# A change to a kernel

A Trainium2 kernel in raw Bass. Each change is traced through the code before it is run; then its result is given, and at the end why.

## The inputs

From the reference program:

~~~python
kernel_name = 'mk_seq_preln_d1_jaxref_r8_9b32d2'
_drawn_inputs = setup_inputs
def setup_inputs(seed: int=0):
    np.random.seed(seed)
    _w = jnp.asarray
    def _L0_attn_setup():
        import jax, jax.numpy as jnp
        import numpy as np
        B, S, E = (2, 256, 256)
        H, KVH, D = (32, 8, 64)
        ROPE_THETA = 10000.0
        def apply_rope(t, pos):
            d = t.shape[-1]
            half = d // 2
            inv_freq = 1.0 / ROPE_THETA ** (jnp.arange(half, dtype=jnp.float32) / half)
            ang = pos[:, None].astype(jnp.float32) * inv_freq[None, :]
            cos = jnp.cos(ang)[None, None]
            sin = jnp.sin(ang)[None, None]
            t1, t2 = (t[..., :half], t[..., half:])
            return jnp.concatenate([t1 * cos - t2 * sin, t1 * sin + t2 * cos], axis=-1).astype(t.dtype)
        key = jax.random.key(seed)
        ks = jax.random.split(key, 5)
        sc = 1.0 / np.sqrt(E)
        return {'x': jax.random.normal(ks[0], (B, S, E), jnp.float32), 'Wq': jax.random.normal(ks[1], (E, H * D), jnp.float32) * sc, 'Wk': jax.random.normal(ks[2], (E, KVH * D), jnp.float32) * sc, 'Wv': jax.random.normal(ks[3], (E, KVH * D), jnp.float32) * sc, 'Wo': jax.random.normal(ks[4], (H * D, E), jnp.float32) * sc}
    _L0_attn_in = _L0_attn_setup()
    def _L0_ffn_setup():
        import jax, jax.numpy as jnp
        import numpy as np
        EPS = 1e-07
        def per_token_quant_int8(x, eps=EPS):
            absmax = jnp.max(jnp.abs(x), axis=-1, keepdims=True)
            scale = jnp.maximum(absmax, eps) / 127.0
            q = jnp.clip(jnp.round(x / scale), -128, 127).astype(jnp.int8)
            return (q, scale)
        key = jax.random.key(seed)
        k1, k2, k3, k4 = jax.random.split(key, 4)
        B, S, IN, OUT = (4, 512, 256, 256)
        x = jax.random.normal(k1, (B, S, IN), dtype=jnp.float32)
        weight = jax.random.randint(k2, (OUT, IN), -127, 128, dtype=jnp.int32).astype(jnp.int8)
        w_scale = jax.random.uniform(k3, (OUT, 1), dtype=jnp.float32) * 0.01 + 0.0001
        bias = jax.random.normal(k4, (OUT,), dtype=jnp.float32)
        return {'x': x, 'weight': weight, 'w_scale': w_scale, 'bias': bias}
    _L0_ffn_in = _L0_ffn_setup()
    _d = {'L0_attn_x': _L0_attn_in['x'], 'L0_attn_Wq': _L0_attn_in['Wq'], 'L0_attn_Wk': _L0_attn_in['Wk'], 'L0_attn_Wv': _L0_attn_in['Wv'], 'L0_attn_Wo': _L0_attn_in['Wo'], 'L0_ffn_weight': _L0_ffn_in['weight'], 'L0_ffn_w_scale': _L0_ffn_in['w_scale'], 'L0_ffn_bias': _L0_ffn_in['bias']}
    _x0 = _d['L0_attn_x']
    _d['L0_attn_x'] = jax.random.normal(jax.random.fold_in(jax.random.key(seed), 1), (4, 512, 256), dtype=_x0.dtype)
    del _x0
    return _d
def setup_inputs(seed=0):
    import zlib
    import numpy as np
    out = dict(_drawn_inputs(seed))
    spreads = {}
    factors = {}
    for name, (base, spread) in spreads.items():
        noise = np.random.default_rng([zlib.crc32(name.encode()), seed]).standard_normal(out[name].shape)
        drawn = base * np.exp(spread * noise) if base else spread * noise
        out[name] = jnp.asarray(drawn.astype(out[name].dtype))
    for name, factor in factors.items():
        out[name] = (out[name] * factor).astype(out[name].dtype)
    return out
~~~

## The kernel

This version passes the check below. Parts that the changes do not touch are left out, as marked.

~~~python
import numpy as np
import concourse.bass as bass
from concourse import mybir
from contextlib import ExitStack
BATCH, SEQ, EMB = 4, 512, 256
HEADS, KV_HEADS, HEAD_DIM = 32, 8, 64
GROUP_HEADS = HEADS // KV_HEADS
LN_EPS, QUANT_EPS, QUANT_MAX = 1e-5, 1e-7, 127.0
P = 128
TOK_TILES = BATCH * SEQ // P
Q_TILES = SEQ // P
K_TILES = EMB // P
STEPS = BATCH * KV_HEADS
UNITS = Q_TILES * GROUP_HEADS
PROJ_TILES = 3
KEYS = 2
GROUP_COLS = (GROUP_HEADS + 2) * HEAD_DIM
QUERY_TILES = (0, 3, 2, 1)
SCORE_GROUPS = ((0, (0, 1, 2, 3)), (1, (0,)), (1, (1,)), (1, (2,)), (1, (3,)),
                (2, (0,)), (2, (1,)), (2, (2,)), (2, (3,)), (3, (0, 1)), (3, (2, 3)))
BLOCKS = tuple((v, k) for v in range(Q_TILES) for k in range(QUERY_TILES[v] + 1))
FIRST_BLOCK = tuple(BLOCKS.index((v, 0)) for v in range(Q_TILES))
SCORE_BANKS, TURN_BANKS, PROBS, TURNED = 3, 2, 5, 4
# ... lines 24 to 28 left out
PROB_SCALE = 2.0 ** 14
VALUE_SCALE = 2.0 ** 10
EXPONENT_BITS = 0x7F800000
LEAST_SUM = 1e-30
ROUND_MAGIC = 1.5 * 2.0 ** 23
# ... lines 34 to 41 stand in the diff
                         cos_table: bass.AP, sin_table: bass.AP, out: bass.AP):
    f32, f32r, bf16, f16 = mybir.dt.float32, mybir.dt.float32r, mybir.dt.bfloat16, mybir.dt.float16
    ALU, ACT, AX = mybir.AluOpType, mybir.ActivationFunctionType, mybir.AxisListType
    x_tiles = x.rearrange("b (i p) e -> p (b i) e", p=P)
    out_tiles = out.rearrange("b (i p) e -> p (b i) e", p=P)
    ctx = ExitStack()
    with ctx:
        def sb(name, shape, dt):
            return ctx.enter_context(nc.sbuf_tensor(name, shape, dt))
        def pb(name):
            return ctx.enter_context(nc.psum_tensor(name, [P, 512], f32))
        def sem(name):
            return ctx.enter_context(nc.semaphore(name))
        ident = sb("ident", [P, P], f32)
# ... lines 56 to 61 stand in the diff
        sin = sb("sin", [P, SEQ], f32)
        resid = sb("resid", [P, TOK_TILES, EMB], f32)
        xT = sb("xT", [P, 2, K_TILES, TOK_TILES * P], f32r)
        value = sb("value", [P, 2, TOK_TILES, KV_HEADS * HEAD_DIM], f16)
        wo = sb("wo", [P, 2, HEADS * HEAD_DIM // P, EMB], f32r)
        wv = sb("wv", [P, 2, K_TILES, KV_HEADS * HEAD_DIM], f32r)
        wg_raw = [sb(f"wg_raw{n}", [P, K_TILES, GROUP_COLS], f32) for n in range(2)]
        wg = [sb(f"wg{n}", [P, 2, K_TILES, GROUP_COLS], f32r) for n in range(2)]
        qT = [sb(f"qT{n}", [P, GROUP_HEADS, SEQ], f32r) for n in range(2)]
        kT = [sb(f"kT{n}", [P, 2, SEQ], f32r) for n in range(2)]
        raw = [sb(f"raw{n}", [P, SEQ], f32)[:, :] for n in range(PROJ_TILES)]
        swp = [sb(f"swp{n}", [P, SEQ], f32)[:, :] for n in range(PROJ_TILES)]
# ... lines 74 to 84 left out
        stats = sb("stats", [P, TOK_TILES, 6], f32)
        mean_var = sb("mean_var", [P, TOK_TILES, 2], f32)
        ve = sb("ve", [P, TOK_TILES], f32)
        root_t = sb("root_t", [P, TOK_TILES], f32)
        tmp = sb("tmp", [P, TOK_TILES], f32)
        rstd = sb("rstd", [P, TOK_TILES], f32)
        fw_raw = o_norm[:, 0:K_TILES * EMB // 4].rearrange("p (k n) -> p k n", k=K_TILES).bitcast(mybir.dt.int32)
        fw_b = sb("fw_b", [P, K_TILES, EMB], bf16)
        fwT = sb("fwT", [P, K_TILES, EMB], bf16)
        fscale = sb("fscale", [P, EMB], f32)
        fbias = sb("fbias", [P, EMB], f32)
        in_scale = sb("in_scale", [P, TOK_TILES], f32)
        in_inv = sb("in_inv", [P, TOK_TILES], f32)
        turned_half = [[probT[n][:, a, :, :].rearrange("p h n -> p (h n)") for a in range(2)] for n in range(TURNED)]
# ... lines 99 to 111 stand in the diff
        x_bank = pb("x_bank")
        s4_bank = s_bank + [ot_bank]
        const_zeroed, const_ready = sem("const_zeroed"), sem("const_ready")
        x_loaded, wv_loaded = [sem(f"x_loaded{b}") for b in range(BATCH)], sem("wv_loaded")
        wo_loaded = [sem(f"wo_loaded{n}") for n in range(WO_STAGES)]
        tables_loaded, ffn_loaded = sem("tables_loaded"), sem("ffn_loaded")
        wg_loaded = [sem(f"wg_loaded{n}") for n in range(2)]
        wv_hi, wv_lo, wo_hi, wo_lo = sem("wv_hi"), sem("wv_lo"), sem("wo_hi"), sem("wo_lo")
        wg_hi, wg_lo = sem("wg_hi"), sem("wg_lo")
        stats_done, aggr_done, ln_step, root_done = sem("stats_done"), sem("aggr_done"), sem("ln_step"), sem("root_done")
        xn_ready, xn_turned, xT_hi, xT_lo = sem("xn_ready"), sem("xn_turned"), sem("xT_hi"), sem("xT_lo")
        v_done, v_hi, v_lo = sem("v_done"), sem("v_hi"), sem("v_lo")
        wv_step, wv_summed, pow_spread, pow_kept = sem("wv_step"), sem("wv_summed"), sem("pow_spread"), sem("pow_kept")
        proj_done, raw_kept = sem("proj_done"), sem("raw_kept")
        swapped = [sem(f"swapped{n}") for n in range(PROJ_TILES)]
        rope_first, rope_second, rope_done, hi_kept, lo_kept = sem("rope_first"), sem("rope_second"), sem("rope_done"), sem("hi_kept"), sem("lo_kept")
        q_placed = [sem(f"q_placed{n}") for n in range(2)]
        scores_done, max_done, exp_done = sem("scores_done"), sem("max_done"), sem("exp_done")
        turned, probT_hi, probT_lo, pv_done = sem("turned"), sem("probT_hi"), sem("probT_lo"), sem("pv_done")
# ... lines 131 to 140 stand in the diff
        def group_no(s, a):
            return s * len(SCORE_GROUPS) + a
# ... lines 143 to 146 left out
        def part_no(s, v):
            return s * Q_TILES + v
        def units_through(G):
            s, a = G // len(SCORE_GROUPS), G % len(SCORE_GROUPS)
            v, heads = SCORE_GROUPS[a]
# ... lines 152 to 157 stand in the diff
                sp.dma_start(raw[k][:, :], w_value[k * P:(k + 1) * P, :]).then_inc(wv_loaded, 16)
            for b in range(BATCH):
                sp.dma_start(resid[:, b * Q_TILES:(b + 1) * Q_TILES, :],
                             x_tiles[:, b * Q_TILES:(b + 1) * Q_TILES, :]).then_inc(x_loaded[b], 16)
            sp.dma_start(cos[:, :], cos_table).then_inc(tables_loaded, 16)
            sp.dma_start(sin[:, :], sin_table).then_inc(tables_loaded, 16)
            sp.dma_start(fw_raw[:, :, :], ffn_weight.rearrange("(t p) k -> p t k", p=P)).then_inc(ffn_loaded, 16)
            sp.dma_start(fscale[:, :], ffn_scale.rearrange("n o -> o n").partition_broadcast(P)).then_inc(ffn_loaded, 16)
            sp.dma_start(fbias[:, :], ffn_bias.rearrange("(o n) -> o n", o=1).partition_broadcast(P)).then_inc(ffn_loaded, 16)
# ... lines 167 to 180 left out
            def place_queries(s, j):
                if not inside(s):
                    return
                sp.wait_ge(lo_kept, tile_no(s, j) + 1)
                if s == 1:
                    sp.wait_ge(q_placed[1 - j], 64)
                    sp.wait_ge(q_placed[j], 64)
                q_hi, q_lo = query_parts(s, j)
                for a in range(2):
                    h = 2 * j + a
# ... lines 191 to 196 stand in the diff
            place_queries(0, 1)
            swap_halves(1, 0)
            swap_halves(1, 1)
            for s in range(STEPS):
                swap_halves(s + 1, 2)
# ... lines 202 to 211 stand in the diff
            def load_group_weights(s):
                if not inside(s):
# ... lines 214 to 216 left out
                nc.gpsimd.dma_start(wg_raw[s % 2][:, :, :],
                                    w_group[s % KV_HEADS:s % KV_HEADS + 1, :, :].rearrange("o (k p) n -> p (o k) n", p=P))\
# ... lines 219 to 221 left out
            nc.gpsimd.memset(ones[:, :], 1.0).then_inc(const_ready, 1)
            nc.gpsimd.memset(ident[:, :], 0.0).then_inc(const_zeroed, 1)
# ... lines 224 to 229 stand in the diff
                                        pattern=[[-1, P]], channel_multiplier=1).then_inc(const_ready, 1)
            nc.gpsimd.affine_select(out=mask[:, :], in_=mask[:, :], compare_op=ALU.is_ge, fill=MASKED, base=0,
                                    pattern=[[-1, P]], channel_multiplier=1).then_inc(const_ready, 1)
# ... lines 233 to 280 left out
            split_group_weights(2)
            load_group_weights(4)
# ... lines 283 to 289 stand in the diff
                rotate_sum(s + 1, 1)
                rotate_first(s + 1, KEYS)
# ... lines 292 to 316 stand in the diff
                pe.wait_ge(xn_ready, t + 1)
                if t >= 4:
                    pe.wait_ge(xT_lo, t - 3)
                for k in range(K_TILES):
                    last = nc.tensor.transpose(s4_bank[t % 4][:, k * P:(k + 1) * P],
                                               xn[t % 2][:, k * P:(k + 1) * P], ident[:, :])
                last.then_inc(xn_turned, 1)
            def split_product(out_ap, left, right, n):
                for k in range(n):
                    for a, b in ((HI, HI), (HI, LO), (LO, HI)):
                        last = nc.tensor.matmul(out_ap, left(a, k), right(b, k),
# ... lines 328 to 340 left out
            def take_x_bank(evacuated, count):
                if x_bank_free[0] is not None:
                    pe.wait_ge(*x_bank_free[0])
                x_bank_free[0] = (evacuated, count)
            def project(s, j):
                if not inside(s):
                    return
                b, w = s // KV_HEADS, wg[s % 2]
                cols = slice(j * P, (j + 1) * P)
                if j == 0:
                    pe.wait_ge(wg_lo, s + 1)
                take_x_bank(raw_kept, tile_no(s, j) + 1)
# ... lines 353 to 359 stand in the diff
            last.then_inc(wv_summed, 1)
            pe.wait_ge(wv_step, K_TILES + 2)
            for g in range(KV_HEADS):
                for a in range(2):
                    last = nc.tensor.matmul(x_bank[HEAD_DIM * a:HEAD_DIM * (a + 1), g:g + 1],
                                            wv_pow[:, g * HEAD_DIM:(g + 1) * HEAD_DIM], ident[:, 0:1],
                                            start=True, stop=True)
            last.then_inc(pow_spread, 1)
# ... lines 368 to 378 left out
            for n in range(K_TILES):
                for k in range(K_TILES):
                    last = nc.tensor.transpose(o_bank[:, :].bitcast(bf16)[:, k * EMB + n * P:k * EMB + (n + 1) * P],
                                               fw_b[:, n, k * P:(k + 1) * P], ident_b[:, :])
            last.then_inc(fw_turned, 1)
            def scores(s, a):
                if not inside(s):
                    return
                G = group_no(s, a)
# ... lines 388 to 396 left out
                for at, h in enumerate(heads):
# ... lines 398 to 400 left out
                    last = nc.tensor.matmul(bank[:, i * P:n], ident_b[:, :], mask[:, :], start=False, stop=True)
                last.then_inc(scores_done, 1)
            def turn(s, t):
                if not inside(s):
                    return
                B = block_no(s, t)
# ... lines 407 to 409 left out
                for h in range(GROUP_HEADS):
                    last = nc.tensor.transpose(t_bank[B % TURN_BANKS][:, h * P:(h + 1) * P], prob[:, B % PROBS, h, :], ident[:, :])
                last.then_inc(turned, 1)
            def attend(s, t):
                if not inside(s):
                    return
                B, b, g = block_no(s, t), s // KV_HEADS, s % KV_HEADS
                v, k = BLOCKS[t]
                pe.wait_ge(probT_lo, B + 1)
                if k == 0 and part_no(s, v):
                    pe.wait_ge(o_normed, part_no(s, v))
                for h in range(GROUP_HEADS):
                    for a, c in ((HI, HI), (HI, LO), (LO, HI)):
                        last = nc.tensor.matmul(o_bank[:, h * HEAD_DIM:(h + 1) * HEAD_DIM], probT[B % TURNED][:, a, h, :],
                                                value[:, c, b * Q_TILES + k, g * HEAD_DIM:(g + 1) * HEAD_DIM],
# ... lines 425 to 437 stand in the diff
            def out_product(s, v):
                if not inside(s):
                    return
                g, J = s % KV_HEADS, part_no(s, v)
                pe.wait_ge(oT_lo, J + 1)
                if J == 0:
                    pe.wait_ge(wo_lo, WO_CHUNKS)
                take_x_bank(resid_added, J + 1)
# ... lines 446 to 455 left out
            for s in range(STEPS + 1):
# ... lines 457 to 462 left out
                turn(s, 1)
                attend(s, 0)
# ... lines 465 to 473 stand in the diff
                scores(s, 10)
                turn(s, 5)
# ... lines 476 to 493 left out
                attend(s, 9)
                scores(s + 1, 1)
# ... lines 496 to 522 stand in the diff
                act.wait_ge(wv_step, K_TILES + 4 + k)
                nc.scalar.activation(wv[:, HI, k, :], raw[k][:, :], ACT.Copy).then_inc(wv_hi, 1)
            def keep_value(t):
                act.wait_ge(v_done, t + 1)
                nc.scalar.activation(value[:, HI, t, :], t_bank[t % 2][:, :], ACT.Copy).then_inc(v_hi, 1)
# ... lines 528 to 533 left out
            def root(n, tiles):
                act.wait_ge(ln_step, n * (LN_STEPS + 1) + 1)
                nc.scalar.activation(root_t[:, tiles], ve[:, tiles], ACT.Sqrt).then_inc(root_done, 1)
            def keep_raw(s, j):
# ... lines 538 to 543 left out
                nc.scalar.activation(raw[j][:, :], x_bank[:, :], ACT.Copy,
                                     scale=(1.0 if j == KEYS else HEAD_DIM ** -0.5)).then_inc(raw_kept, 1)
# ... lines 546 to 569 left out
                    keep_high(0, HIGH_FIRST[t])
            keep_value(TOK_TILES - 1)
# ... lines 572 to 577 stand in the diff
                a = [n for n, (w, heads) in enumerate(SCORE_GROUPS) if w == v and h in heads][0]
                G, u, blocks = group_no(s, a), v * GROUP_HEADS + h, QUERY_TILES[v] + 1
                n, at, first_block = blocks * P, SCORE_GROUPS[a][1].index(h), block_no(s, FIRST_BLOCK[v])
# ... lines 581 to 588 left out
            def keep_probT(s, t):
                if not inside(s):
                    return
                B = block_no(s, t)
# ... lines 593 to 595 left out
                nc.scalar.activation(turned_half[B % TURNED][HI], t_bank[B % TURN_BANKS][:, :], ACT.Copy,
                                     scale=PROB_SCALE).then_inc(probT_hi, 1)
            def keep_oT(s, v):
                if not inside(s):
                    return
                J = part_no(s, v)
                act.wait_ge(o_turned, J + 1)
                if J:
                    act.wait_ge(wo_done, J)
                nc.scalar.activation(oT[:, HI, :], ot_bank[:, 0:EMB], ACT.Copy).then_inc(oT_hi, 1)
            act.wait_ge(wo_lo, WO_CHUNKS)
            keep_raw(1, 0)
            keep_raw(1, 1)
# ... lines 609 to 614 stand in the diff
                exponentials(s, 1, 2)
                keep_high(s + 1, 0)
# ... lines 617 to 636 left out
                exponentials(s, 3, 3)
# ... lines 638 to 682 stand in the diff
                    (tmp, lambda o: nc.vector.reciprocal(o, root_t[:, tiles])),
                    (tmp, lambda o: nc.vector.tensor_tensor(o, tmp[:, tiles], ve[:, tiles], ALU.mult)),
                    (tmp, lambda o: nc.vector.tensor_tensor(o, tmp[:, tiles], root_t[:, tiles], ALU.add)),
                    (tmp, lambda o: nc.vector.tensor_scalar(o, tmp[:, tiles], 0.5, None, ALU.mult)),
                    (rstd, lambda o: nc.vector.reciprocal(o, tmp[:, tiles])),
                ):
# ... lines 689 to 694 stand in the diff
                for t in range(first_tile, end_tile):
                    dve.wait_ge(stats_done, done + end_tile)
                    nc.vector.bn_aggr(mean_var[:, t, :], stats[:, t, :]).then_inc(aggr_done, 1)
                dve.wait_ge(aggr_done, done + end_tile)
            dve.wait_ge(wv_loaded, 32)
            for k in range(K_TILES):
                nc.vector.scalar_tensor_tensor(out=wv_abs[k][:, :], in0=raw[k][:, :], scalar=-1.0, in1=raw[k][:, :],
                                               op0=ALU.mult, op1=ALU.max).then_inc(wv_step, 1)
# ... lines 703 to 765 left out
            def keep_probT_low(s, t):
                if not inside(s):
                    return
                B = block_no(s, t)
# ... lines 770 to 773 left out
            def maxima(s, a):
                if not inside(s):
                    return
                G = group_no(s, a)
# ... lines 778 to 794 left out
            def normalise_output(s, v):
                if not inside(s):
                    return
                J = part_no(s, v)
# ... lines 799 to 806 left out
            def keep_oT_low(s, v):
                if not inside(s):
                    return
                J = part_no(s, v)
                dve.wait_ge(oT_hi, J + 1)
                nc.vector.tensor_tensor(oT[:, LO, :], ot_bank[:, 0:EMB], oT[:, HI, :].bitcast(f32),
                                        ALU.subtract).then_inc(oT_lo, 1)
            def add_product(s, v):
                if not inside(s):
                    return
                J, t = part_no(s, v), s // KV_HEADS * Q_TILES + QUERY_TILES[v]
                dve.wait_ge(wo_done, J + 1)
# ... lines 819 to 928 stand in the diff
    one = np.float32(1.0)
# ... lines 930 to 954 left out
~~~

## The check

Each version is built for the chip and then run in the instruction-level simulator with its race detector on. The run must end, and the outputs must be finite and agree with the reference within bounds. A version can fail by a data race, a semaphore race, a deadlock, NaN or inf, wrong values, a read of memory that it has not written, or a refusal by the build. The simulator fills memory that was never written with NaN and refuses most reads of bytes that still belong to an earlier tile. The race detector takes semaphore waits and drains, with what follows from them, as order. Queue order serves between TensorE's matmuls and transposes, except in the row-tile case below; on another engine it does not order a compute instruction's write after an earlier compute instruction's read, whatever the distance. It also counts as data races, when nothing orders them, two engines on one PSUM bank and 32-partition quadrant, reads included; two matmuls from different row tiles of one tiling mode into one bank and quadrant; and two Pool instructions in which different Q7 cores both read or both write the same 16 partitions, the cores being counted from each operand's start partition. A wait on an engine's compute instruction covers its earlier compute instructions. Most reads of SBUF or PSUM bytes last written under another tensor's name are refused, padding included.

## Change 1, to the kernel above

~~~diff
--- before.py
+++ after.py
@@ -34,8 +34,11 @@
 HI, LO = 0, 1
 WO_STAGES = 6
 WO_CHUNKS = HEADS * HEAD_DIM // (2 * P)
-DONE_TILES = TOK_TILES - Q_TILES
-FINISH_LAG = 4
+LOOP_TILES = TOK_TILES - Q_TILES
+LAST_TILE = TOK_TILES - 1
+ROOT_BITS = float(0x5F3759DF)
+NEWTON = 3
+CHAIN_OPS = 2 + 3 * NEWTON
 LN_STEPS = 5
 def attention_ffn_kernel(nc: bass.Bass, x: bass.AP, w_group: bass.AP, w_value: bass.AP, w_out: bass.AP,
                          ffn_weight: bass.AP, ffn_scale: bass.AP, ffn_bias: bass.AP,
@@ -56,6 +59,7 @@
         ident_b = sb("ident_b", [P, P], bf16)
         mask = sb("mask", [P, P], bf16)
         zero = sb("zero", [P, 1], f32)
+        magic = sb("magic", [P, 2], f32)
         ones = sb("ones", [P, P], f32)
         pow_rows = sb("pow_rows", [P, KV_HEADS], f32)
         cos = sb("cos", [P, SEQ], f32)
@@ -99,13 +103,21 @@
         wo_stage = [prob[:, n, :, :].rearrange("p h n -> p (h n)") for n in range(PROBS)] + \
                    [probT[0][:, :, :, :].rearrange("p a h n -> p (a h n)").bitcast(f32)]
         xn = [turned_half[3][n].bitcast(f32) for n in range(2)]
-        qi = [turned_half[0][n][:, 0:EMB].bitcast(bf16) for n in range(2)]
-        qiT = [turned_half[1][n][:, 0:K_TILES * P].rearrange("p (k n) -> p k n", k=K_TILES).bitcast(bf16) for n in range(2)]
+        def spent(f, a):
+            return value[:, a, f % LOOP_TILES, :]
+        def done_xn(f):
+            return spent(f, HI).bitcast(f32)
+        def q_magic(f):
+            return spent(f, LO).bitcast(f32)
+        def qi(f):
+            return spent(f, HI)[:, 0:EMB].bitcast(bf16)
+        def qiT(f):
+            return spent(f, HI)[:, EMB:2 * EMB].rearrange("p (k n) -> p k n", k=K_TILES).bitcast(bf16)
+        def scaled(f):
+            return spent(f, LO).bitcast(f32)
+        def ffn16(f):
+            return spent(f, HI)[:, 0:EMB]
         wv_abs, wv_pow, wv_inv = swp, swp[0], swp[1]
-        q_real, row_scaled = ([raw[n][:, c * EMB:(c + 1) * EMB] for n in range(2)] for c in range(2))
-        q_magic, scaled = ([swp[n][:, c * EMB:(c + 1) * EMB] for n in range(2)] for c in range(2))
-        ffn16 = [turned_half[2][n][:, 0:EMB] for n in range(2)]
-        xn_all = value[:, 0, :, :].bitcast(f32)
         s_bank = [pb(f"s_bank{n}") for n in range(SCORE_BANKS)]
         t_bank = [pb(f"t_bank{n}") for n in range(TURN_BANKS)]
         o_bank, ot_bank = pb("o_bank"), pb("ot_bank")
@@ -131,10 +143,11 @@
         inv_done, o_normed, o_turned = sem("inv_done"), sem("o_normed"), sem("o_turned")
         oT_hi, oT_lo, wo_done, resid_added = sem("oT_hi"), sem("oT_lo"), sem("wo_done"), sem("resid_added")
         fw_cast, fw_turned, fwT_kept = sem("fw_cast"), sem("fw_turned"), sem("fwT_kept")
-        amax_done, scale_step, q_ready, q_turned = sem("amax_done"), sem("scale_step"), sem("q_ready"), sem("q_turned")
-        q_scaled, q_rounded, product_scaled = sem("q_scaled"), sem("q_rounded"), sem("product_scaled")
-        qT_kept, ffn_done, out_scaled, biased = sem("qT_kept"), sem("ffn_done"), sem("out_scaled"), sem("biased")
-        out_ready, stored = sem("out_ready"), sem("stored")
+        norm_step, xn_done, last_xn_done = sem("norm_step"), sem("xn_done"), sem("last_xn_done")
+        amax_done, in_scale_done, in_inv_done = sem("amax_done"), sem("in_scale_done"), sem("in_inv_done")
+        q_rounded, q_ready, q_turned, qT_kept = sem("q_rounded"), sem("q_ready"), sem("q_turned"), sem("qT_kept")
+        ffn_done, product_scaled, biased, out_ready = sem("ffn_done"), sem("product_scaled"), sem("biased"), sem("out_ready")
+        last_biased, last_ready, stored = sem("last_biased"), sem("last_ready"), sem("stored")
         block = ctx.enter_context(nc.Block())
         def tile_no(s, j):
             return s * PROJ_TILES + j
@@ -152,6 +165,18 @@
             return unit_no(s, v, heads[-1]) + 1
         def inside(s):
             return 0 <= s < STEPS
+        def token_tile(f):
+            return f // Q_TILES * Q_TILES + QUERY_TILES[f % Q_TILES]
+        def batch_end(s):
+            return (s // KV_HEADS - 1) * Q_TILES if KV_HEADS <= s < STEPS else None
+        def tiles_at(s, phase, count):
+            if not KV_HEADS <= s < STEPS or not 0 <= s % KV_HEADS - phase < Q_TILES // count:
+                return ()
+            first = batch_end(s) + (s % KV_HEADS - phase) * count
+            return tuple(range(first, first + count))
+        def done_tile(s):
+            tiles = tiles_at(s, Q_TILES, 1)
+            return tiles[0] if tiles else None
         @block.sync
         def _(sp):
             for k in range(K_TILES):
@@ -191,6 +216,15 @@
                     rows = slice(64 * a, 64 * a + 64)
                     sp.dma_start(qT[s % 2][0:64, h, :].bitcast(f32), q_hi[rows, :].bitcast(f32)).then_inc(q_placed[j], 16)
                     sp.dma_start(qT[s % 2][64:128, h, :].bitcast(f32), q_lo[rows, :].bitcast(f32)).then_inc(q_placed[j], 16)
+            def store_tile(f):
+                if f is None:
+                    return
+                if f == LAST_TILE:
+                    sp.wait_ge(last_ready, 1)
+                else:
+                    sp.wait_ge(out_ready, f + 1)
+                t = token_tile(f)
+                sp.dma_start(out_tiles[:, t, :], resid[:, t, :]).then_inc(stored, 16)
             for j in range(PROJ_TILES):
                 swap_halves(0, j)
             place_queries(0, 0)
@@ -202,10 +236,11 @@
                 place_queries(s + 1, 0)
                 swap_halves(s + 2, 0)
                 place_queries(s + 1, 1)
+                store_tile(done_tile(s - 1))
                 swap_halves(s + 2, 1)
-            for t in range(TOK_TILES):
-                sp.wait_ge(out_ready, t + 1)
-                sp.dma_start(out_tiles[:, t, :], resid[:, t, :]).then_inc(stored, 16)
+            store_tile(done_tile(STEPS - 1))
+            for f in range(LOOP_TILES, TOK_TILES):
+                store_tile(f)
             sp.wait_ge(stored, 16 * TOK_TILES)
         @block.gpsimd
         def _(pool):
@@ -224,6 +259,8 @@
             nc.gpsimd.memset(ident_b[:, :], 0.0).then_inc(const_zeroed, 1)
             nc.gpsimd.memset(mask[:, :], 0.0).then_inc(const_zeroed, 1)
             nc.gpsimd.memset(zero[:, :], 0.0).then_inc(const_zeroed, 1)
+            nc.gpsimd.memset(magic[:, 0:1], ROUND_MAGIC).then_inc(const_ready, 1)
+            nc.gpsimd.memset(magic[:, 1:2], -ROUND_MAGIC).then_inc(const_ready, 1)
             pool.wait_ge(const_zeroed, 4)
             for m in (ident, ident_b):
                 nc.gpsimd.affine_select(out=m[:, :], in_=m[:, :], compare_op=ALU.not_equal, fill=1.0, base=0,
@@ -283,7 +320,55 @@
             rotate_second(1, 0)
             rotate_first(1, 0)
             rotate_sum(1, 0)
+            def done_rstd(s):
+                if not KV_HEADS < s < STEPS or s % KV_HEADS != 1:
+                    return
+                first = batch_end(s)
+                tiles = slice(first, first + Q_TILES)
+                at = first // Q_TILES * CHAIN_OPS
+                v, y, w = ve[:, tiles], rstd[:, tiles], tmp[:, tiles]
+                pool.wait_ge(aggr_done, TOK_TILES + first + Q_TILES)
+                nc.gpsimd.tensor_scalar(v, mean_var[:, tiles, 1], LN_EPS, None, ALU.add).then_inc(norm_step, 1)
+                pool.wait_ge(norm_step, at + 1)
+                nc.gpsimd.tensor_scalar(y.bitcast(mybir.dt.int32), v.bitcast(mybir.dt.int32), -0.5, ROOT_BITS,
+                                        ALU.mult, ALU.add).then_inc(norm_step, 1)
+                for n in range(NEWTON):
+                    pool.wait_ge(norm_step, at + 3 * n + 2)
+                    nc.gpsimd.tensor_tensor(w, y, y, ALU.mult).then_inc(norm_step, 1)
+                    pool.wait_ge(norm_step, at + 3 * n + 3)
+                    nc.gpsimd.tensor_tensor(w, w, v, ALU.mult).then_inc(norm_step, 1)
+                    pool.wait_ge(norm_step, at + 3 * n + 4)
+                    nc.gpsimd.tensor_scalar(w, w, -0.5, 1.5, ALU.mult, ALU.add).then_inc(norm_step, 1)
+                    pool.wait_ge(norm_step, at + 3 * n + 5)
+                    nc.gpsimd.tensor_tensor(y, y, w, ALU.mult).then_inc(norm_step, 1)
+            def normalise_done(f):
+                if f < LOOP_TILES:
+                    pool.wait_ge(norm_step, (f // Q_TILES + 1) * CHAIN_OPS)
+                else:
+                    pool.wait_ge(ln_step, 2 * (LN_STEPS + 1))
+                    pool.wait_ge(out_ready, f % LOOP_TILES + 1)
+                nc.gpsimd.tensor_scalar(done_xn(f), resid[:, token_tile(f), :], mean_var[:, f, 0:1], rstd[:, f:f + 1],
+                                        ALU.subtract, ALU.mult).then_inc(xn_done, 1)
+            def scale_inputs(tiles):
+                if not tiles:
+                    return
+                pool.wait_ge(amax_done, tiles[-1] + 1)
+                cols = slice(tiles[0], tiles[-1] + 1)
+                nc.gpsimd.tensor_scalar(in_scale[:, cols], in_scale[:, cols], QUANT_EPS, 1.0 / QUANT_MAX,
+                                        ALU.max, ALU.mult).then_inc(in_scale_done, len(tiles))
+            def add_bias(f):
+                if f is None:
+                    return
+                pool.wait_ge(product_scaled, f + 1)
+                nc.gpsimd.tensor_tensor(ffn16(f), scaled(f), fbias[:, :], ALU.add).then_inc(biased, 1)
+            def add_residual(f):
+                if f is None:
+                    return
+                t = token_tile(f)
+                pool.wait_ge(biased, f + 1)
+                nc.gpsimd.tensor_tensor(resid[:, t, :], resid[:, t, :], ffn16(f), ALU.add).then_inc(out_ready, 1)
             for s in range(STEPS):
+                scale_inputs(tiles_at(s, 3, 2))
                 keep_low(s + 1, 0)
                 rotate_first(s + 1, 1)
                 rotate_second(s + 1, 1)
@@ -292,25 +377,22 @@
                 rotate_second(s + 1, KEYS)
                 rotate_sum(s + 1, KEYS)
                 keep_low(s + 1, 1)
+                done_rstd(s)
+                for f in tiles_at(s, 2, 2):
+                    normalise_done(f)
+                add_bias(done_tile(s))
+                add_residual(done_tile(s))
                 keep_low(s + 1, KEYS)
                 split_group_weights(s + 3)
                 load_group_weights(s + 5)
                 rotate_second(s + 2, 0)
                 rotate_first(s + 2, 0)
                 rotate_sum(s + 2, 0)
-            def scale_columns(t):
-                pool.wait_ge(product_scaled, t + 1)
-                if t >= 2:
-                    pool.wait_ge(biased, t - 1)
-                nc.gpsimd.tensor_tensor(scaled[t % 2], row_scaled[t % 2], fscale[:, :], ALU.mult).then_inc(out_scaled, 1)
-            def add_residual(t):
-                pool.wait_ge(biased, t + 1)
-                nc.gpsimd.tensor_tensor(resid[:, t, :], resid[:, t, :], ffn16[t % 2], ALU.add).then_inc(out_ready, 1)
-            for t in range(TOK_TILES + 1):
-                if t < TOK_TILES:
-                    scale_columns(t)
-                if t >= 1:
-                    add_residual(t - 1)
+            for f in range(LOOP_TILES, LAST_TILE):
+                normalise_done(f)
+            for f in range(LOOP_TILES, LAST_TILE):
+                add_bias(f)
+                add_residual(f)
         @block.tensor
         def _(pe):
             def turn_xn(t):
@@ -353,7 +435,7 @@
                 split_product(x_bank[:, :],
                               lambda a, k: w[:, a, k, cols],
                               lambda c, k: xT[:, c, k, b * SEQ:(b + 1) * SEQ], K_TILES).then_inc(proj_done, 1)
-            pe.wait_ge(const_ready, 4)
+            pe.wait_ge(const_ready, 6)
             pe.wait_ge(wv_step, K_TILES)
             for k in range(K_TILES):
                 last = nc.tensor.matmul(o_bank[:, :], ones[:, :], wv_abs[k][:, :], start=(k == 0), stop=(k == K_TILES - 1))
@@ -425,13 +507,42 @@
                                                 start=(k == 0 and h == 0 and (a, c) == (HI, HI)),
                                                 stop=(k == QUERY_TILES[v] and (a, c) == (LO, HI)), skip_group_check=True)
                 last.then_inc(pv_done, 1)
+            ot_bank_free = [(xT_lo, TOK_TILES)]
+            def take_ot_bank(evacuated, count):
+                pe.wait_ge(*ot_bank_free[0])
+                ot_bank_free[0] = (evacuated, count)
+            def turn_quant(f):
+                if f is None:
+                    return
+                pe.wait_ge(q_ready, f + 1)
+                bank = ot_bank if f < LOOP_TILES else t_bank[f % TURN_BANKS]
+                if f < LOOP_TILES:
+                    take_ot_bank(qT_kept, f + 1)
+                elif f >= LOOP_TILES + TURN_BANKS:
+                    pe.wait_ge(qT_kept, f - TURN_BANKS + 1)
+                for k in range(K_TILES):
+                    last = nc.tensor.transpose(bank[:, :].bitcast(bf16)[:, k * P:(k + 1) * P],
+                                               qi(f)[:, k * P:(k + 1) * P], ident_b[:, :])
+                last.then_inc(q_turned, 1)
+            def ffn_product(f):
+                if f is None:
+                    return
+                pe.wait_ge(qT_kept, f + 1)
+                bank = x_bank if f < LOOP_TILES else s_bank[f % SCORE_BANKS]
+                if f < LOOP_TILES:
+                    take_x_bank(product_scaled, f + 1)
+                elif f >= LOOP_TILES + SCORE_BANKS:
+                    pe.wait_ge(product_scaled, f - SCORE_BANKS + 1)
+                for k in range(K_TILES):
+                    last = nc.tensor.matmul(bank[:, 0:EMB], qiT(f)[:, k, :], fwT[:, k, :],
+                                            start=(k == 0), stop=(k == K_TILES - 1))
+                last.then_inc(ffn_done, 1)
             def turn_output(s, v):
                 if not inside(s):
                     return
                 J = part_no(s, v)
                 pe.wait_ge(o_normed, J + 1)
-                if J:
-                    pe.wait_ge(oT_lo, J)
+                take_ot_bank(oT_lo, J + 1)
                 for a in range(2):
                     last = nc.tensor.transpose(ot_bank[:, a * P:(a + 1) * P], o_norm[:, a * P:(a + 1) * P], ident[:, :])
                 last.then_inc(o_turned, 1)
@@ -465,9 +576,11 @@
                 turn(s, 2)
                 out_product(s - 1, 3)
                 scores(s, 7)
+                turn_quant(done_tile(s))
                 turn(s, 3)
                 scores(s, 8)
                 scores(s, 9)
+                ffn_product(done_tile(s))
                 turn_output(s, 0)
                 turn(s, 4)
                 project(s + 2, 0)
@@ -496,27 +609,11 @@
                 scores(s + 1, 2)
                 out_product(s, 2)
                 scores(s + 1, 3)
-            def turn_quant(t):
-                pe.wait_ge(q_ready, t + 1)
-                if t >= 2:
-                    pe.wait_ge(qT_kept, t - 1)
-                for k in range(K_TILES):
-                    last = nc.tensor.transpose(t_bank[t % 2][:, :].bitcast(bf16)[:, k * P:(k + 1) * P],
-                                               qi[t % 2][:, k * P:(k + 1) * P], ident_b[:, :])
-                last.then_inc(q_turned, 1)
-            def ffn_product(t):
-                pe.wait_ge(qT_kept, t + 1)
-                if t >= 4:
-                    pe.wait_ge(product_scaled, t - 3)
-                for k in range(K_TILES):
-                    last = nc.tensor.matmul(s4_bank[t % 4][:, 0:EMB], qiT[t % 2][:, k, :], fwT[:, k, :],
-                                            start=(k == 0), stop=(k == K_TILES - 1))
-                last.then_inc(ffn_done, 1)
-            turn_quant(0)
-            for t in range(TOK_TILES):
-                if t + 1 < TOK_TILES:
-                    turn_quant(t + 1)
-                ffn_product(t)
+            turn_quant(LOOP_TILES)
+            for f in range(LOOP_TILES, TOK_TILES):
+                if f + 1 < TOK_TILES:
+                    turn_quant(f + 1)
+                ffn_product(f)
         @block.scalar
         def _(act):
             for k in range(K_TILES):
@@ -572,6 +669,19 @@
             act.wait_ge(fw_turned, 1)
             nc.scalar.activation(fwT[:, :, :].rearrange("p k n -> p (k n)"), o_bank[:, :].bitcast(bf16)[:, 0:2 * EMB],
                                  ACT.Copy).then_inc(fwT_kept, 1)
+            def round_tile(f):
+                if f is None:
+                    return
+                if f == 0:
+                    act.wait_ge(const_ready, 6)
+                act.wait_ge(in_inv_done, f + 1)
+                nc.scalar.activation(q_magic(f), done_xn(f), ACT.Identity, bias=magic[:, 0:1],
+                                     scale=in_inv[:, f:f + 1]).then_inc(q_rounded, 1)
+            def to_whole(f):
+                if f is None:
+                    return
+                act.wait_ge(q_rounded, f + 1)
+                nc.scalar.activation(qi(f), q_magic(f), ACT.Identity, bias=magic[:, 1:2]).then_inc(q_ready, 1)
             def exponentials(s, v, h):
                 if not inside(s):
                     return
@@ -609,6 +719,8 @@
             for h in range(GROUP_HEADS):
                 exponentials(0, 0, h)
             for s in range(STEPS + 1):
+                if s == STEPS:
+                    root(1, slice(LOOP_TILES, LAST_TILE))
                 exponentials(s, 1, 0)
                 exponentials(s, 1, 1)
                 keep_probT(s, 0)
@@ -638,45 +750,26 @@
                 keep_probT(s, 7)
                 keep_high(s + 1, KEYS)
                 keep_probT(s, 8)
+                round_tile(done_tile(s + 1))
                 keep_probT(s, 9)
+                to_whole(done_tile(s + 1))
+                if s == STEPS:
+                    root(2, slice(LAST_TILE, TOK_TILES))
                 keep_oT(s, 2)
                 keep_raw(s + 2, 1)
                 for h in range(GROUP_HEADS):
                     exponentials(s + 1, 0, h)
-            root(1, slice(0, DONE_TILES))
-            def scale_tile(t):
-                act.wait_ge(scale_step, 2 * (t // Q_TILES) + 2)
-                if t >= 2:
-                    act.wait_ge(q_rounded, t - 1)
-                nc.scalar.activation(q_real[t % 2], xn_all[:, t, :], ACT.Copy,
-                                     scale=in_inv[:, t:t + 1]).then_inc(q_scaled, 1)
-            def keep_quant(t):
-                act.wait_ge(q_turned, t + 1)
-                if t >= 2:
-                    act.wait_ge(ffn_done, t - 1)
-                nc.scalar.activation(qiT[t % 2].rearrange("p k n -> p (k n)"),
-                                     t_bank[t % 2][:, :].bitcast(bf16)[:, 0:EMB], ACT.Copy).then_inc(qT_kept, 1)
-            def scale_product(t):
-                act.wait_ge(ffn_done, t + 1)
-                if t >= 2:
-                    act.wait_ge(out_scaled, t - 1)
-                nc.scalar.activation(row_scaled[t % 2], s4_bank[t % 4][:, 0:EMB], ACT.Copy,
-                                     scale=in_scale[:, t:t + 1]).then_inc(product_scaled, 1)
-            scale_tile(0)
-            scale_tile(1)
-            for t in range(TOK_TILES + 1):
-                if t == 2:
-                    root(2, slice(DONE_TILES, TOK_TILES))
-                if t < TOK_TILES:
-                    keep_quant(t)
-                if t + 2 < TOK_TILES:
-                    scale_tile(t + 2)
-                if t >= 1:
-                    scale_product(t - 1)
+            for f in range(LOOP_TILES, TOK_TILES):
+                round_tile(f)
+                to_whole(f)
         @block.vector
         def _(dve):
             def normaliser(n, tiles):
+                add_eps(n, tiles)
+                finish_root(n, tiles)
+            def add_eps(n, tiles):
                 nc.vector.tensor_scalar(ve[:, tiles], mean_var[:, tiles, 1], LN_EPS, None, ALU.add).then_inc(ln_step, 1)
+            def finish_root(n, tiles):
                 dve.wait_ge(root_done, n + 1)
                 at = n * (LN_STEPS + 1) + 1
                 for out_ap, fn in (
@@ -689,6 +782,12 @@
                     fn(out_ap[:, tiles]).then_inc(ln_step, 1)
                     at += 1
                     dve.wait_ge(ln_step, at)
+            def done_statistics(f):
+                if f is None:
+                    return
+                t, s = token_tile(f), f // Q_TILES * KV_HEADS + KV_HEADS - 1
+                dve.wait_ge(resid_added, part_no(s, f % Q_TILES) + 1)
+                nc.vector.bn_stats(stats[:, f, :], resid[:, t, :]).then_inc(stats_done, 1)
             def tile_statistics(t):
                 nc.vector.bn_stats(stats[:, t, :], resid[:, t, :]).then_inc(stats_done, 1)
             def aggregate(first_tile, end_tile, done):
@@ -819,110 +918,128 @@
                 if J:
                     dve.wait_ge(resid_added, J)
                 nc.vector.tensor_tensor(resid[:, t, :], x_bank[:, 0:EMB], resid[:, t, :], ALU.add).then_inc(resid_added, 1)
-            def early_statistics(s, t):
+            def batch_statistics(s, n):
+                if s % KV_HEADS == 0 and KV_HEADS <= s < STEPS:
+                    done_statistics(batch_end(s) + n)
+            def batch_aggregate(s):
+                if s % KV_HEADS == 0 and KV_HEADS <= s < STEPS:
+                    aggregate(batch_end(s), batch_end(s) + Q_TILES, TOK_TILES)
+            def last_statistics(s, v):
                 if s == STEPS - 1:
-                    tile_statistics(t)
+                    done_statistics(LOOP_TILES + v)
+            def absolute_maximum(f):
+                if f == LAST_TILE:
+                    dve.wait_ge(last_xn_done, 1)
+                else:
+                    dve.wait_ge(xn_done, f + 1)
+                nc.vector.tensor_reduce(in_scale[:, f:f + 1], done_xn(f), AX.X, ALU.max,
+                                        apply_absolute_value=True).then_inc(amax_done, 1)
+            def invert_scales(tiles):
+                if not tiles:
+                    return
+                dve.wait_ge(in_scale_done, tiles[-1] + 1)
+                cols = slice(tiles[0], tiles[-1] + 1)
+                nc.vector.reciprocal(in_inv[:, cols], in_scale[:, cols]).then_inc(in_inv_done, len(tiles))
+            def keep_quant(f):
+                if f is None:
+                    return
+                bank = ot_bank if f < LOOP_TILES else t_bank[f % TURN_BANKS]
+                dve.wait_ge(q_turned, f + 1)
+                nc.vector.tensor_scalar(qiT(f).rearrange("p k n -> p (k n)"), bank[:, :].bitcast(bf16)[:, 0:EMB],
+                                        QUANT_MAX, -QUANT_MAX - 1.0, ALU.min, ALU.max).then_inc(qT_kept, 1)
+            def scale_product(f):
+                if f is None:
+                    return
+                bank = x_bank if f < LOOP_TILES else s_bank[f % SCORE_BANKS]
+                dve.wait_ge(ffn_done, f + 1)
+                nc.vector.scalar_tensor_tensor(out=scaled(f), in0=bank[:, 0:EMB], scalar=in_scale[:, f:f + 1],
+                                               in1=fscale[:, :], op0=ALU.mult, op1=ALU.mult).then_inc(product_scaled, 1)
+            def scale_input(f):
+                dve.wait_ge(amax_done, f + 1)
+                nc.vector.tensor_scalar(in_scale[:, f:f + 1], in_scale[:, f:f + 1], QUANT_EPS, 1.0 / QUANT_MAX,
+                                        ALU.max, ALU.mult).then_inc(in_scale_done, 1)
+                invert_scales((f,))
             maxima(0, 0)
             maxima(0, 1)
             maxima(0, 2)
             for s in range(STEPS + 1):
                 normalise_output(s - 1, 3)
+                if s == STEPS:
+                    aggregate(LOOP_TILES, LAST_TILE, TOK_TILES)
+                    add_eps(1, slice(LOOP_TILES, LAST_TILE))
                 maxima(s, 3)
                 maxima(s, 4)
                 maxima(s, 5)
                 keep_probT_low(s, 0)
+                invert_scales(tiles_at(s, 3, 2))
                 keep_oT_low(s - 1, 3)
+                if s == STEPS:
+                    finish_root(1, slice(LOOP_TILES, LAST_TILE))
                 maxima(s, 6)
                 invert_sums(s, 0)
                 keep_probT_low(s, 1)
                 add_product(s - 1, 3)
                 normalise_output(s, 0)
                 keep_probT_low(s, 2)
-                early_statistics(s, 0)
+                batch_statistics(s, 0)
                 maxima(s, 7)
+                keep_quant(done_tile(s))
                 maxima(s, 8)
-                early_statistics(s, 1)
                 keep_probT_low(s, 3)
-                early_statistics(s, 2)
+                batch_statistics(s, 1)
                 maxima(s, 9)
-                early_statistics(s, 3)
+                scale_product(done_tile(s))
                 keep_probT_low(s, 4)
                 maxima(s, 10)
-                early_statistics(s, 4)
+                batch_statistics(s, 2)
                 keep_oT_low(s, 0)
                 invert_sums(s, 1)
                 normalise_output(s, 1)
-                early_statistics(s, 5)
+                batch_statistics(s, 3)
                 keep_probT_low(s, 5)
-                early_statistics(s, 6)
                 keep_probT_low(s, 6)
                 add_product(s, 0)
-                early_statistics(s, 7)
                 keep_oT_low(s, 1)
                 keep_probT_low(s, 7)
-                early_statistics(s, 8)
+                batch_aggregate(s)
+                last_statistics(s, 0)
                 add_product(s, 1)
-                early_statistics(s, 9)
                 invert_sums(s, 2)
                 keep_probT_low(s, 8)
                 normalise_output(s, 2)
-                early_statistics(s, 10)
                 keep_probT_low(s, 9)
+                for f in tiles_at(s, 2, 2):
+                    absolute_maximum(f)
+                last_statistics(s, 1)
                 maxima(s + 1, 0)
                 keep_oT_low(s, 2)
                 invert_sums(s, 3)
-                early_statistics(s, 11)
                 maxima(s + 1, 1)
                 maxima(s + 1, 2)
                 add_product(s, 2)
-            aggregate(0, DONE_TILES, TOK_TILES)
-            normaliser(1, slice(0, DONE_TILES))
-            def prepare(b):
-                tiles = slice(b * Q_TILES, (b + 1) * Q_TILES)
-                for t in range(b * Q_TILES, (b + 1) * Q_TILES):
-                    nc.vector.tensor_scalar(xn_all[:, t, :], resid[:, t, :], mean_var[:, t, 0:1], rstd[:, t:t + 1],
-                                            ALU.subtract, ALU.mult).then_inc(xn_ready, 1)
-                for t in range(b * Q_TILES, (b + 1) * Q_TILES):
-                    dve.wait_ge(xn_ready, TOK_TILES + t + 1)
-                    nc.vector.tensor_reduce(in_scale[:, t:t + 1], xn_all[:, t, :], AX.X, ALU.max,
-                                            apply_absolute_value=True).then_inc(amax_done, 1)
-                dve.wait_ge(amax_done, (b + 1) * Q_TILES)
-                nc.vector.tensor_scalar(in_scale[:, tiles], in_scale[:, tiles], QUANT_EPS, 1.0 / QUANT_MAX,
-                                        ALU.max, ALU.mult).then_inc(scale_step, 1)
-                dve.wait_ge(scale_step, 2 * b + 1)
-                nc.vector.reciprocal(in_inv[:, tiles], in_scale[:, tiles]).then_inc(scale_step, 1)
-            def round_tile(t):
-                dve.wait_ge(q_scaled, t + 1)
-                nc.vector.tensor_scalar(q_magic[t % 2], q_real[t % 2], QUANT_MAX, ROUND_MAGIC,
-                                        ALU.min, ALU.add).then_inc(q_rounded, 1)
-            def to_whole(t):
-                dve.wait_ge(q_rounded, t + 1)
-                if t >= 2:
-                    dve.wait_ge(q_turned, t - 1)
-                nc.vector.tensor_scalar(qi[t % 2], q_magic[t % 2], ROUND_MAGIC, -QUANT_MAX - 1.0,
-                                        ALU.subtract, ALU.max).then_inc(q_ready, 1)
-            def add_bias(t):
-                dve.wait_ge(out_scaled, t + 1)
-                if t >= 2:
-                    dve.wait_ge(out_ready, t - 1)
-                nc.vector.tensor_tensor(ffn16[t % 2], scaled[t % 2], fbias[:, :], ALU.add).then_inc(biased, 1)
-            prepare(0)
-            for t in range(DONE_TILES, TOK_TILES):
-                dve.wait_ge(resid_added, STEPS * Q_TILES)
-                tile_statistics(t)
-            aggregate(DONE_TILES, TOK_TILES, TOK_TILES)
-            for t in range(TOK_TILES + FINISH_LAG):
-                b = t // Q_TILES
-                if t == Q_TILES:
-                    normaliser(2, slice(DONE_TILES, TOK_TILES))
-                if t < TOK_TILES:
-                    round_tile(t)
-                if t % Q_TILES == 0 and b + 1 < BATCH:
-                    prepare(b + 1)
-                if t < TOK_TILES:
-                    to_whole(t)
-                if t >= FINISH_LAG:
-                    add_bias(t - FINISH_LAG)
+                last_statistics(s, 2)
+            last = LAST_TILE
+            done_statistics(last)
+            aggregate(last, last + 1, TOK_TILES)
+            add_eps(2, slice(last, last + 1))
+            absolute_maximum(LOOP_TILES)
+            finish_root(2, slice(last, last + 1))
+            scale_input(LOOP_TILES)
+            dve.wait_ge(out_ready, last % LOOP_TILES + 1)
+            nc.vector.tensor_scalar(done_xn(last), resid[:, token_tile(last), :], mean_var[:, last, 0:1], rstd[:, last:last + 1],
+                                    ALU.subtract, ALU.mult).then_inc(last_xn_done, 1)
+            for f in range(LOOP_TILES + 1, TOK_TILES):
+                absolute_maximum(f)
+                scale_input(f)
+                keep_quant(f - 1)
+                scale_product(f - 1)
+            keep_quant(last)
+            scale_product(last)
+            dve.wait_ge(product_scaled, last + 1)
+            nc.vector.tensor_tensor(ffn16(last), scaled(last), fbias[:, :], ALU.add).then_inc(last_biased, 1)
+            dve.wait_ge(last_biased, 1)
+            nc.vector.tensor_tensor(resid[:, token_tile(last), :], resid[:, token_tile(last), :], ffn16(last),
+                                    ALU.add).then_inc(last_ready, 1)
 _OUTS = [((BATCH, SEQ, EMB), "float32")]
 def rope_tables():
     half = HEAD_DIM // 2
~~~

### Trace

1. The diff, in order.
- Constants: `DONE_TILES` and `FINISH_LAG` go. `LOOP_TILES` = 12, `LAST_TILE` = 15, `NEWTON = 3` and `CHAIN_OPS = 2 + 3 * NEWTON` = 11 come.
- New tensor `magic` [P, 2] f32. The finishing buffers move into `value`, through `spent(f, a)`.
- New semaphores `norm_step`, `xn_done`, `in_scale_done`, `in_inv_done`, `last_*`. New helpers `token_tile`, `batch_end`, `tiles_at`, `done_tile`.
- SP: `store_tile` inside the loop.
- Pool: two memsets on `const_ready`; `done_rstd`, `normalise_done`, `scale_inputs`, `add_bias`, `add_residual`.
- PE: the wait on `const_ready` goes from 4 to 6; `take_ot_bank`, `turn_quant` and `ffn_product` use `ot_bank` and `x_bank` in the loop, and `t_bank` and `s_bank` at the tail.
- ACT: `round_tile`, `to_whole`, moved `root` calls. DVE: batch statistics, maxima, inverses, clamps, products and a tail for tile 15.

2. Schedule by hand. At s=8, `batch_end` = 0 and DVE takes statistics of f=0..3. `done_rstd` acts at s=9. `tiles_at(s, 2, 2)` gives (0,1) at s=10 and (2,3) at s=11. `tiles_at(s, 3, 2)` gives (0,1) at s=11 and (2,3) at s=12. `done_tile` gives 0..3 for s=12..15. The last batch in the loop starts at s=24 with first = 8, so s=28..31 handle f=8..11. The maxima at the end of s=10 precede the scaling at s=11, and `round_tile(done_tile(s + 1))` at s=11 rounds f=0. The phases agree.

3. Does the reuse of `value` overwrite live bytes? Slot f % 12 holds 512 f16 elements per half, 1024 bytes, exactly 256 f32. Batch 0's attention reads slots 0..3. `done_statistics` waits `resid_added` for step 7's parts, which follow `wo_done` and so the PE's earlier `attend` reads; `done_rstd` waits `aggr_done`. For f=12 the slot is 0 again, and `pool.wait_ge(out_ready, f % LOOP_TILES + 1)` waits for the last reader of `ffn16(0)`. Closed.

4. Within one slot, HI holds `done_xn`, then `qi` in its lower half, `qiT` in its upper half, and `ffn16`. `to_whole` overwrites `done_xn` after `q_rounded` f+1, whose round came after `in_inv_done`, so after the maximum. `qiT` is written after `q_turned`. `ffn16` is written after `product_scaled`, which is behind `ffn_done` and `qT_kept`. LO holds `q_magic`, then `scaled`, written after `ffn_done`, which is behind `q_ready`. All names are `value`. Closed.

5. Constants. `const_ready` now receives ones, two magic memsets, two ident selects and mask: 6. The PE waits 6, and ACT waits 6 before `magic` is read. Other waits on it, if any, lie in unprinted lines.

6. PSUM in the loop. `turn_quant(f)` takes `ot_bank` after the previous `oT_lo` evacuation and records `(qT_kept, f + 1)`; `turn_output(s, 0)` then waits for it. `ffn_product` similarly registers `product_scaled` in `x_bank_free`. The evacuations are DVE work with waits on `q_turned` and `ffn_done`. Pool operands there are all SBUF, which matters since the Trainium skill's GPSIMD page gives that engine no PSUM access.

7. The reciprocal root on Pool. Do the waits in `done_rstd` match its increments? Take the first batch, first = 0, at = 0. The eps add makes 1, and waits before the guess ask 1. The guess makes 2. For n=0:
- `w = y*y` waits 2 and makes 3;
- `w = w*v` waits 3 and makes 4;
- `w = -0.5*w + 1.5` waits 4 and makes 5;
- `y = y*w` waits 5 and makes 6.
There are four increments per trip, not three.

8. n=1 starts with `pool.wait_ge(norm_step, at + 3 * n + 2)` = 5. That value is reached by the tensor_scalar of trip 0. The sixth instruction, `nc.gpsimd.tensor_tensor(y, y, w, ALU.mult)`, may still be running. The next instruction, `tensor_tensor(w, y, y, ALU.mult)`, reads `y`, which the sixth writes, and writes `w`, which the sixth reads. Does queue order cover this? The check says that outside TensorE it does not order a write after an earlier read, and no wait that covers the sixth and no drain stands between them. The GPSIMD page's per-core slices could keep a core's own partitions in order on silicon, yet that gives the detector no ordering. The pair on `w` is therefore unordered.

9. The deficit grows. In n=1 the second operation waits 6 but reads `w` made at count 7; the third waits 7 and needs 8; the fourth waits 8 and needs 9. In n=2 the waits are 8, 9, 10 and 11, while the needed counts are 10, 11, 12 and 13. The true chain is 2 + 4*3 = 14 increments against `CHAIN_OPS` = 11.

10. Later consumers. `normalise_done(0)` waits `(0 + 1) * CHAIN_OPS` = 11 and reads `rstd`, which the fourteenth instruction writes. For the second batch at = 11, so its guess waits 12, already passed by the first batch's 14, although its own eps add makes 15. All thresholds are too low, so nothing hangs here. All increments come from Pool in order, so this is a missing data order rather than different increments meeting one wait.

11. Numerics of that chain, if it ran in order: the int32 view is rounded in fp32, which the initial guess tolerates, and three Newton trips bring about fp32 accuracy. `round_tile` is one fma plus 1.5*2^23, and its integers survive bf16; the clamp comes later at 127 and -128. No wrong value is seen. `magic` adds only 8 bytes of data per partition, and the operand forms show no illegality.

12. Tail. The last tile uses `last_xn_done`, `last_biased` and `last_ready`, so DVE does not share Pool's semaphores. Root 1 follows `add_eps(1)`, and root 2 follows `add_eps(2)`; the order on ACT and DVE has no cycle in the printed lines.

13. Weighing: the build and the early steps should run; at s=9 the Pool chain reaches its second Newton trip with a wait one short, on every schedule. The forecast is a data race on `tmp` and `rstd`, found before any value comparison.

Verdict before the run: it fails with a data race (chance of passing: 3 in 100).

### Result

The version failed with a data race.

~~~text
RaceCondition: Single-core race (core 0)
READ(rstd) without proper synchronization with prior op WRITE(rstd) which is Pool instruction #187, but this READ is only synchronized with Pool instructions through #186.
Prior Instruction I-1314 :  PL TensorTensor wait:S[norm_step]>=5 out=[dt.float32@rstd_set:[[16, 128], [1, 4]]] in=[dt.float32@rstd_set:[[16, 128], [1, 4]], dt.float32@tmp_set:[[16, 128], [1, 4]]] op=AluOpType.mult  update:S[norm_step]++1
Current Instruction I-1316 :  PL TensorTensor wait:S[norm_step]>=5 out=[dt.float32@tmp_set:[[16, 128], [1, 4]]] in=[dt.float32@rstd_set:[[16, 128], [1, 4]], dt.float32@rstd_set:[[16, 128], [1, 4]]] op=AluOpType.mult  update:S[norm_step]++1
~~~

## Trying a fix

Steps 7 to 10 found this. I-1314 is trip 0's `nc.gpsimd.tensor_tensor(y, y, w, ALU.mult)`, Pool instruction #187; I-1316 opens trip 1, and both wait for `norm_step` 5, so I-1316 is ordered only through #186. It needs 6: a stride of 4 in the waits and in `CHAIN_OPS`.

~~~diff
--- before.py
+++ after.py
@@ -39,5 +39,5 @@
 ROOT_BITS = float(0x5F3759DF)
 NEWTON = 3
-CHAIN_OPS = 2 + 3 * NEWTON
+CHAIN_OPS = 2 + 4 * NEWTON
 LN_STEPS = 5
 def attention_ffn_kernel(nc: bass.Bass, x: bass.AP, w_group: bass.AP, w_value: bass.AP, w_out: bass.AP,
@@ -334,11 +334,11 @@
                                         ALU.mult, ALU.add).then_inc(norm_step, 1)
                 for n in range(NEWTON):
-                    pool.wait_ge(norm_step, at + 3 * n + 2)
+                    pool.wait_ge(norm_step, at + 4 * n + 2)
                     nc.gpsimd.tensor_tensor(w, y, y, ALU.mult).then_inc(norm_step, 1)
-                    pool.wait_ge(norm_step, at + 3 * n + 3)
+                    pool.wait_ge(norm_step, at + 4 * n + 3)
                     nc.gpsimd.tensor_tensor(w, w, v, ALU.mult).then_inc(norm_step, 1)
-                    pool.wait_ge(norm_step, at + 3 * n + 4)
+                    pool.wait_ge(norm_step, at + 4 * n + 4)
                     nc.gpsimd.tensor_scalar(w, w, -0.5, 1.5, ALU.mult, ALU.add).then_inc(norm_step, 1)
-                    pool.wait_ge(norm_step, at + 3 * n + 5)
+                    pool.wait_ge(norm_step, at + 4 * n + 5)
                     nc.gpsimd.tensor_tensor(y, y, w, ALU.mult).then_inc(norm_step, 1)
             def normalise_done(f):
~~~

The waits in each chain become `at` plus 1, then 2 to 13, each equal to the increments made so far, and the chain ends at 14. `CHAIN_OPS` becomes 14, so later batches start at 14 and 28, and `normalise_done` waits for 14, 28 or 42. No wait exceeds its supply, so no deadlock is added. The main risk is a second fault after s=9, in the reused slots of `value` or in the tail, which the first run never reached. Chance of passing: 80 in 100.

The patched version passed the check.

The pass confirms the recount: the patch cures the fault in the check; it was not run on a chip. Each wait now equals the count of its producer, so no more order is added than the chain needs. The batch base, which `CHAIN_OPS` also sets, was not tested apart from the new stride. The patch gives up no part of the change, and the printed code shows no other place to mend.

## Why change 1 failed

The rule comes from the check: outside TensorE, a read of an earlier result and a write over bytes read earlier each need a wait or a drain, on one engine too. Before the change DVE did this work in `normaliser`, with the square root on ACT, and `at += 1` and `dve.wait_ge(ln_step, at)` followed every operation of its loop.

Whether a chip would be harmed is open: all operands start at one partition, and the stale reads on the Trainium skill's GPSIMD page are between different cores.

The trace in hindsight. The forecast was right. Steps 7 and 8 decided it: four increments per trip against a stride of three, and the wait of 5 before the first operation of n=1.

Step 10 is false in "All thresholds are too low": in the first batch the waits 1 to 5, for the guess and trip n=0, are exact; the shortfall starts at n=1.

Step 12 is false where it says that DVE does not share Pool's semaphores: at the tail `scale_input` on DVE raises `in_scale_done`, which Pool's `scale_inputs` raises in the loop. It did no harm in the check, since the patched version keeps this and passed.

Step 8 also names the write of `tmp` after its read; the message names the read of `rstd` after its write, which the step describes too. The patched version orders both.

The recount in step 9 holds. The pass of the patched version settles, for the check, the doubts on `value` reuse, the banks and the tail, and those that step 5 left on other waits for `const_ready`.

To carry over. When a loop chains operations on one engine other than TensorE through one semaphore, count the increments per trip and compare them with the stride in the waits, with the chain-length constant, and with the base of the next batch.
